# A change to a kernel

A Trainium2 kernel in raw Bass. Each change is traced through the code before it is run; then its result is given, and at the end why.

## The inputs

From the reference program:

~~~python
kernel_name = 'mk_cond_resid_d4_seqx_r8_055f47'
~~~

The reference program's inputs, by name, type and shape:

~~~text
x: float32 [8, 128, 512]
itok_B_2_6: int32 [8]
itok_B_1_7: int32 [8]
itok_B_0_23: int32 [8]
itok_Bx16_0_63: int32 [8, 16]
itok_B_207_1644: int32 [8]
L0_cond_W_gate: float32 [1376, 512]
L0_cond_W_up: float32 [1376, 512]
L0_cond_W_down: float32 [512, 1376]
L0_cond_A_gate: float32 [1, 16, 16, 512]
L0_cond_B_gate: float32 [1, 16, 1376, 16]
L0_cond_A_up: float32 [1, 16, 16, 512]
L0_cond_B_up: float32 [1, 16, 1376, 16]
L0_cond_A_down: float32 [1, 16, 16, 1376]
L0_cond_B_down: float32 [1, 16, 512, 16]
L1_cond_weight: float32 [512, 512]
L1_cond_bias: float32 [512]
L1_cond_lora_a_weights: float32 [8, 16, 512]
L1_cond_lora_b_weights: float32 [8, 512, 16]
L1_cond_scaling_factors: float32 [8]
L2_cond_W: float32 [512, 512]
L2_cond_b: float32 [512]
L2_cond_lora_As: float32 [32, 512, 16]
L2_cond_lora_Bs: float32 [32, 16, 512]
L3_cond_Wq: float32 [4096, 512]
L3_cond_Wk: float32 [1024, 512]
L3_cond_Wv: float32 [1024, 512]
L3_cond_Wo: float32 [512, 4096]
L3_cond_q_norm_w: float32 [128]
L3_cond_k_norm_w: float32 [128]
L3_cond_k_cache: float32 [64, 32, 8, 128]
L3_cond_v_cache: float32 [64, 32, 8, 128]
~~~

## The kernel

This version passes the check below. Parts that the changes do not touch are left out, as marked.

~~~python
from contextlib import ExitStack
import numpy as np
import concourse.bass as bass
from concourse import mybir
F32 = mybir.dt.float32
F32R = mybir.dt.float32r
I32 = mybir.dt.int32
ALU = mybir.AluOpType
ACT = mybir.ActivationFunctionType
AX = mybir.AxisListType
P = 128
B, S, H = 8, 128, 512
KT = H // P
R = 16
F = 1376
FT = -(-F // P)
FP = FT * P
B_TILES = ((0, 3), (3, 7), (7, 11))
BLK = 4
NT = B * S
TB = BLK * S
D, HQ, HK = 128, 32, 8
REP = HQ // HK
PAGES, PSIZE, NPP = 64, 32, 16
L = NPP * PSIZE
LT = L // P
# ... lines 27 to 30 left out
HP = G * REP
# ... lines 32 to 39 left out
PASSES = ((0, 0), (0, 1), (1, 0))
class Count:
    def __init__(self, sem, base=0):
        self.sem, self.base, self.n = sem, base, 0
# ... lines 44 to 48 left out
def build_program(nc, a):
# ... lines 50 to 53 left out
    with ctx:
        def sem(name):
            return ctx.enter_context(nc.semaphore(name))
        def tensor(scope, name, shape, dt=F32):
            return scope.enter_context(nc.sbuf_tensor(name, shape, dt))
        bank = [ctx.enter_context(nc.psum_tensor(f"bank{i}", [P, 512], F32)) for i in range(2)]
        wide = [ctx.enter_context(nc.psum_tensor(f"wide{i}", [P, 1024], F32)) for i in range(2)]
        tail = [ctx.enter_context(nc.psum_tensor(f"tail{i}", [P, 512], F32)) for i in range(2)]
        ident = tensor(ctx, "ident", [P, P])
        lane = tensor(ctx, "lane", [P, 1], I32)
# ... lines 64 to 68 left out
        pair_mask = tensor(ctx, "pair_mask", [P, BLK])
# ... lines 70 to 72 left out
        seqlens = tensor(ctx, "seqlens", [P, B], I32)
        table = tensor(ctx, "table", [P, B, LT, P // PSIZE], I32)
# ... lines 75 to 79 left out
        row_pair = tensor(ctx, "row_pair", [P, B // 2], I32)
# ... lines 81 to 83 left out
        kv_f = tensor(ctx, "kv_f", [P, B * LT])
        scale1 = tensor(ctx, "scale1", [P, 2])
        prime = tensor(ctx, "prime", [P, 20])
# ... lines 87 to 97 stand in the diff
        s_dve = sem("dve_step")
        w012 = ExitStack()
        xT = tensor(w012, "xT", [P, KT, NT])
        xh = tensor(w012, "xh", [P, 2, KT, NT], F32R)
        w_raw = tensor(w012, "w_raw012", [P, 4, H])
        wT = tensor(w012, "wT", [P, 2, 2, 2, KT, P], F32R)
        NB = [4 * (e - f) * 2 * P for f, e in B_TILES]
        with ExitStack() as gathered:
            b_raw = [tensor(gathered, f"b_raw{i}", [P, 4, n // 4]) for i, n in enumerate(NB)]
        with ExitStack() as split:
            b_hl = [tensor(split, f"b_hl{i}", [P, 4, n // 4], F32R) for i, n in enumerate(NB)]
# ... lines 109 to 117 left out
        t_hl = tensor(w012, "t_hl", [P, 2, NT], F32R)
        tm = tensor(w012, "tm", [P, 2, TB])
# ... lines 120 to 128 left out
        with ExitStack() as first:
            a_raw = tensor(first, "a_raw", [P, B, 2 * KT * R])
        with ExitStack() as ring:
            act_hl = tensor(ring, "act_hl", [P, 2, 2, TB], F32R)
# ... lines 133 to 136 left out
        bias1 = tensor(w012, "bias1", [P, KT])
        bias2 = tensor(w012, "bias2", [P, KT])
        w012.close()
        def flat(t, names):
            return t.rearrange(f"p {names} -> p ({names})")
        w_gu = flat(w_raw[:, :, :], "s h").rearrange("p (s w k c) -> p s w k c", s=2, w=2, k=KT)
# ... lines 143 to 145 left out
        th = flat(t_hl[:, :, :], "w n").rearrange("p (c i n) -> p c i n", c=2, i=2)
        rows_raw = flat(ad_raw[:, :, :], "b n")[:, 0:2 * H].rearrange("p (c h) -> p c h", c=2)
# ... lines 148 to 159 left out
        s_init = sem("out_started")
        s_bias = sem("biases_loaded")
        s_x = [sem(f"x_piece{i}_loaded") for i in range(2 * KT)]
# ... lines 163 to 168 stand in the diff
        s_araw = sem("gate_up_a_loaded")
        s_ahi = sem("gate_up_a_high_part_ready")
        s_alo = sem("gate_up_a_low_part_ready")
        s_braw = [sem(f"gate_up_b_gathered{i}") for i in range(len(B_TILES))]
        s_bpart = sem("gate_up_b_third_rounded")
        s_bhi = sem("gate_up_b_high_part_ready")
        s_blo = sem("gate_up_b_low_part_ready")
        s_ta = sem("gate_up_a_rows_full")
        s_tm = sem("gate_up_a_rows_masked")
        s_thi = sem("gate_up_a_rows_high_part_ready")
# ... lines 179 to 181 left out
        s_act = sem("act_ready")
# ... lines 183 to 187 left out
        s_wdlo = sem("down_tile_low_part_ready")
        s_acthi = sem("act_high_part_ready")
        s_actlo = sem("act_low_part_ready")
        s_d = sem("down_tile_used")
        s_rraw = [sem(f"{n}_rows_gathered") for n in ("down_b", "b1", "b2")]
        s_rhi = sem("b_rows_high_part_ready")
        s_rlo = sem("b_rows_low_part_ready")
# ... lines 195 to 200 left out
        s_tf = sem("a_rows_full")
        s_mask = sem("a_rows_masked")
        s_thih = sem("a_rows_high_part_ready")
        s_tloh = sem("a_rows_low_part_ready")
# ... lines 205 to 212 left out
        def half(c):
            return slice(c * TB, (c + 1) * TB)
# ... lines 215 to 219 left out
        def quarter(stage, h):
            return QUARTERS[(stage * KT + h) % len(QUARTERS)]
# ... lines 222 to 230 left out
        def in_samples(t):
            return t.rearrange("p (s n) -> p s n", s=BLK)
        with nc.Block() as block:
            @block.sync
            def _(sp):
                def load_x(c):
                    for k in range(KT):
                        sp.dma_start(xT[:, k, half(c)], a["x_in"][:, k, half(c)]).then_inc(s_x[c * KT + k], 16)
                def load_gate_up(j):
                    sp.dma_start(flat(w_gu[:, j % 2], "w k c"), a["w_gate_up"][j].rearrange("p w k c -> p (w k c)")).then_inc(s_wr[j % 2], 16)
                def load_down(j):
                    sp.dma_start(w_raw[:, wd_slot(j), :], a["w_down"][j]).then_inc(s_wdr[wd_slot(j)], 16)
                def adapter_of(i, count):
                    held = [sp.alloc_register(f"adapter{i}_{b}") for b in range(B)]
                    sp.load(held, adapters[0:1, i, :])
# ... lines 246 to 268 stand in the diff
                for b in range(B):
                    sp.dma_start(flat(a12_raw[1][:, b], "k r"), a["a2"][bass.ds(own[b], 1)].rearrange("o p n -> (o p) n")).then_inc(s_a12[1], 16)
                for i, name in enumerate(("w1", "w2")):
                    if i:
                        sp.wait_ge(s_d, 2 * FT)
                        sp.dma_start(normw[:, 0, :], a["L3_cond_q_norm_w"].rearrange("(o d) -> o d", o=1).to_broadcast([P, D])).then_inc(s_in, 16)
                        sp.dma_start(normw[:, 1, :], a["L3_cond_k_norm_w"].rearrange("(o d) -> o d", o=1).to_broadcast([P, D])).then_inc(s_in, 16)
                        sp.dma_start(freq[:, :], a["inv_freq"].rearrange("(o d) -> o d", o=1).to_broadcast([P, D // 2])).then_inc(s_in, 16)
                        sp.wait_ge(s_w12lo, 1)
                    else:
                        sp.wait_ge(s_wdlo, FT)
                    sp.dma_start(flat(w_raw[:, :, :], "t h"), a[name].rearrange("p k h -> p (k h)")).then_inc(s_w12[i], 16)
                sp.wait_ge(s_ropemade, 1)
                sp.dma_start(rope_scratch.rearrange("b p n -> p b n"), rope_all.rearrange("p b i j d -> p b (i j d)")).then_inc(s_ropest, 16)
                for c in range(2):
                    sp.wait_ge(s_xl, 2 * 2 * KT + (c + 1) * KT)
                    for i in range(c * BLK, (c + 1) * BLK):
                        sp.dma_start(x_scratch[i].rearrange("p (t c) -> p t c", t=2 * KT),
                                     xh[:, :, :, i * S:(i + 1) * S].rearrange("p i k c -> p (i k) c").bitcast(F32)).then_inc(s_xs, 16)
                    for i in range(c * BLK, (c + 1) * BLK):
                        sp.wait_ge(m_free[i % 2], i // 2 + 1)
                        sp.dma_start(out[i], x_tok[:, i, :]).then_inc(s_init, 16)
                sp.wait_ge(s_ropest, 16)
            @block.gpsimd
            def _(pool):
                nc.gpsimd.iota(lane[:, :], [[0, 1]], base=0, channel_multiplier=1).then_inc(s_const, 1)
                nc.gpsimd.memset(ident[:, :], 0.0).then_inc(s_const, 1)
                nc.gpsimd.memset(hot32[:, :], 1.0).then_inc(s_const, 1)
                pool.wait_ge(s_const, 3)
                nc.gpsimd.affine_select(ident[:, :], ident[:, :], [[-1, P]], ALU.not_equal, 1.0, base=0,
                                        channel_multiplier=1).then_inc(s_const, 1)
                nc.gpsimd.affine_select(hot32[:, :], hot32[:, :], [[-PSIZE, P // PSIZE]], ALU.is_ge, 0.0, base=0,
                                        channel_multiplier=1).then_inc(s_const, 1)
                pool.wait_ge(s_const, 5)
                nc.gpsimd.affine_select(hot32[:, :], hot32[:, :], [[PSIZE, P // PSIZE]], ALU.is_ge, 0.0, base=PSIZE - 1,
                                        channel_multiplier=-1).then_inc(s_const, 1)
                def gather(dst, index, src, done):
# ... lines 306 to 313 stand in the diff
                    if i == 0:
                        pool.wait_ge(s_adlo, 2)
                    else:
                        pool.wait_ge(s_rlo, i)
                    for c in range(2):
                        gather(rows_raw[:, c, :], row_half[:, i, c:c + 1], a[name], s_rraw[i])
                pool.wait_ge(s_d, 2 * FT)
                load_projections(nc, a, 0, w_raw3, wkv_raw, s_w)
# ... lines 322 to 357 stand in the diff
                    if j == B_TILES[i][0] and c == 0:
                        pe.wait_ge(s_blo, (i + 1) * (B // 2))
                    if j == 0:
                        pe.wait_ge(s_tlo, 2 * c + 2)
                    for w in range(2):
# ... lines 363 to 370 stand in the diff
                lora_a()
                main(1, 0)
                lora_b(0, 0)
# ... lines 374 to 388 left out
                def down_main(c, j):
                    n = c * FT + j
                    if c == 0:
                        pe.wait_ge(s_wdlo, j + 1)
                    pe.wait_ge(s_actlo, n + 1)
                    for h in range(KT):
                        if c and j == 0 and h >= 2:
                            pe.wait_ge(s_x1, h - 1)
                        for w_part, x_part in PASSES:
                            last = nc.tensor.matmul(quarter(c, h), wd_hl(j)[:, w_part, h * P:(h + 1) * P], act_hl[:, n % 2, x_part, :],
                                                    start=(j == 0 and w_part + x_part == 0), stop=False)
                    return last
                def down_a_rows(c, j):
# ... lines 402 to 425 stand in the diff
                        b_rows(c, h, bd_hl)
                def to_tokens(c):
                    for i in range(c * BLK, (c + 1) * BLK):
                        if i >= 2:
                            pe.wait_ge(m_free[i % 2], i // 2)
                        for k in range(KT):
                            last = nc.tensor.transpose(TOKENS[i % 2][:, k * P:(k + 1) * P], xT[:, k, i * S:(i + 1) * S], ident[:, :])
                        last.then_inc(m_full[i % 2], 1)
                pe.wait_ge(s_const, 4)
                for layer, (a_part, w_part_of, b_part) in enumerate(((a1_hl, w1_hl, b1_hl), (a2_hl, w2_hl, b2_hl))):
                    pe.wait_ge(s_a12lo, 2 * layer + 2)
                    for c in range(2):
                        stage = 2 * layer + 2 + c
                        pe.wait_ge(s_xl, (stage - 1) * KT)
                        for k in range(KT):
                            last = a_rows(c, a_part[:, c, k, :], lambda i: xh[:, i, k, half(c)], k == 0, k == KT - 1)
                        last.then_inc(s_tf, 1)
                        pe.wait_ge(s_w12lo, layer + 1)
                        for h in range(KT):
# ... lines 445 to 450 left out
                            if h >= 1:
                                if h == 1:
                                    pe.wait_ge(s_rlo, layer + 2)
                                    pe.wait_ge(s_tloh, stage + 1)
                                    b_rows(stage, 0, b_part)
                                b_rows(stage, h, b_part)
                            if stage == 5 and h == 2:
                                pe.wait_ge(s_x1, 5 * KT)
                                to_tokens(0)
                pe.wait_ge(s_x1, 6 * KT)
                to_tokens(1)
# ... lines 462 to 478 stand in the diff
                        ac.copy(xh[:, 0, k, half(c)], xT[:, k, half(c)]).then_inc(s_xhi0, 1)
                def high_gate_up(j):
# ... lines 481 to 487 stand in the diff
                    width = NB[i] // 4
# ... lines 489 to 497 stand in the diff
                        if j:
                            act_e.wait_ge(s_act, 2 * (j - 1) + c + 1)
                        ac.activation(silu[:, c, :], gate_up_place(j, c, 0), ACT.Silu).then_inc(s_si, 1)
                def high_t():
# ... lines 502 to 511 stand in the diff
                        act_e.wait_ge(s_main, FT - 1)
                    else:
                        act_e.wait_ge(s_gu, 14 if j < 9 else 2 * FT)
                    ac.copy(wd_hl(j)[:, 0, :], w_raw[:, wd_slot(j), :]).then_inc(s_wdhi, 1)
                def high_act(n):
                    c, j = divmod(n, FT)
                    act_e.wait_ge(s_act, 2 * j + c + 1)
                    if n >= 2:
                        act_e.wait_ge(s_d, n - 1)
                    else:
                        act_e.wait_ge(s_blo, len(B_STEPS))
                    ac.copy(act_hl[:, n % 2, 0, :], act[:, j, half(c)]).then_inc(s_acthi, 1)
                def high_a12(i, dst):
                    act_e.wait_ge(s_a12[i], 16 * B)
                    if i:
                        act_e.wait_ge(s_d, 2 * FT)
                    for c in range(2):
                        ac.copy(dst[:, c, :, 0:BLK * R].rearrange("p k (s r) -> p k s r", s=BLK),
                                a12_raw[i][:, c * BLK:(c + 1) * BLK].rearrange("p s k r -> p k s r")).then_inc(s_a12hi, 1)
                def high_w12(i, dst):
                    act_e.wait_ge(s_w12[i], 16)
                    act_e.wait_ge(s_d, 2 * FT if i else FT + 6)
                    ac.copy(dst[:, 0], w_raw[:, :, :]).then_inc(s_w12hi, 1)
                def high_tail(stage):
# ... lines 536 to 542 stand in the diff
                        act_e.wait_ge(s_x1, stage * KT + h + 1)
# ... lines 544 to 557 stand in the diff
                    high_b(n)
                high_t()
                for j in range(FT):
                    high_silu(j)
                    if j + 2 < FT:
                        high_gate_up(j + 2)
# ... lines 564 to 566 left out
                    if j == 4:
                        act_e.wait_ge(s_adraw, 16 * B)
                        for c in range(2):
                            ac.copy(ad_hl[:, :, c, 0:BLK * R].rearrange("p j (s r) -> p j s r", s=BLK),
                                    ad_raw[:, c * BLK:(c + 1) * BLK, :].rearrange("p s (j r) -> p j s r", r=R)).then_inc(s_adhi, 1)
# ... lines 572 to 576 left out
                for n in range(2, 2 * FT):
                    if n + 2 < FT:
                        high_down(n + 2)
# ... lines 580 to 586 stand in the diff
                    if n == FT + 3:
                        updated(0)
                    if n == FT + 5:
                        act_e.wait_ge(s_main, FT)
                        high_rows(1, b1_hl)
# ... lines 592 to 602 stand in the diff
                last.then_inc(s_sincos, 1)
                updated(2)
                high_tail(3)
                updated(3)
                high_tail(4)
                updated(4)
                high_tail(5)
                def tokens(c):
                    for i in range(c * BLK, (c + 1) * BLK, 2):
                        act_e.wait_ge(m_full[0], i // 2 + 1)
                        ac.copy(x_tok[:, i, :], TOKENS[0]).then_inc(m_free[0], 1)
# ... lines 614 to 617 left out
            def _(dve):
# ... lines 619 to 622 left out
                    dve.wait_ge(s_dve, step.value())
                def low_x0(c):
                    for k in range(KT):
# ... lines 626 to 646 stand in the diff
                    v.tensor_tensor(t_hl[2 * R:2 * 2 * R, w, half(c)], tm[2 * R:2 * 2 * R, w, :], t_hl[2 * R:2 * 2 * R, w, half(c)],
                                    ALU.subtract).then_inc(s_tlo, 1)
                def gated(j):
                    for c in range(2):
                        dve.wait_ge(s_si, 2 * j + c + 1)
                        v.tensor_tensor(act[:, j, half(c)], silu[:, c, :], gate_up_place(j, c, 1), ALU.mult).then_inc(s_act, 1)
                def low_down(j):
                    dve.wait_ge(s_wdhi, j + 1)
                    v.tensor_tensor(wd_hl(j)[:, 1, :], w_raw[:, wd_slot(j), :], wd_hl(j)[:, 0, :], ALU.subtract).then_inc(s_wdlo, 1)
                def low_act(n):
                    c, j = divmod(n, FT)
# ... lines 658 to 665 stand in the diff
                        parts = [dst[:, c, :, p * BLK * R:(p + 1) * BLK * R].rearrange("p k (s r) -> p k s r", s=BLK) for p in range(2)]
                        v.tensor_tensor(parts[1], a12_raw[i][:, c * BLK:(c + 1) * BLK].rearrange("p s k r -> p k s r"), parts[0],
                                        ALU.subtract).then_inc(s_a12lo, 1)
                def low_w12(i, dst):
                    dve.wait_ge(s_w12hi, i + 1)
                    v.tensor_tensor(dst[:, 1], w_raw[:, :, :], dst[:, 0], ALU.subtract).then_inc(s_w12lo, 1)
                def mask_tail(stage):
                    c = stage % 2
                    mask = masks[:, (0, 0, 1, 2, 3, 3)[stage], :]
                    dve.wait_ge(s_tf, stage + 1)
                    if stage >= 2:
                        dve.wait_ge(s_tloh, stage - 1)
                    v.tensor_tensor(in_samples(tm[:, c, :]), in_samples(tail[c][:, :]),
# ... lines 679 to 686 stand in the diff
                        dve.wait_ge(s_grp, stage * KT + h + 1)
                        if bias is None:
                            ins = v.tensor_tensor(xT[:, h, half(c)], quarter(stage, h), xT[:, h, half(c)], ALU.add)
                        else:
                            ins = v.scalar_tensor_tensor(xT[:, h, half(c)], quarter(stage, h), bias[:, h:h + 1], xT[:, h, half(c)], ALU.add, ALU.add)
                        ins.then_inc(s_x1, 1)
                def low_x(stage):
                    c = stage % 2
                    for h in range(KT):
                        dve.wait_ge(s_xh, stage * KT + h + 1)
                        v.tensor_tensor(xh[:, 1, h, half(c)], xT[:, h, half(c)], xh[:, 0, h, half(c)], ALU.subtract).then_inc(s_xl, 1)
                def adapter_rows():
                    dve.wait_ge(s_const, 1)
                    v.tensor_scalar(lane_part[:, 0:1], lane[:, :], R - 1, None, ALU.bitwise_and)
                    v.tensor_scalar(lane_part[:, 1:2], lane[:, :], R, None, ALU.bitwise_and)
                    then(v.tensor_scalar(lane_part[:, 2:3], lane[:, :], 2 * R, None, ALU.bitwise_and))
# ... lines 703 to 709 stand in the diff
                    v.tensor_scalar(row_pair[:, :], own_pair[:, 0, :], float(R), bits[:, 2:3], ALU.mult, ALU.add)
                    four = own_pair[:, :, :].rearrange("p i (c t) -> p i c t", t=2)
                    then(v.tensor_tensor(half_step[:, :, :], four[:, :, :, 1], four[:, :, :, 0], ALU.subtract))
# ... lines 713 to 718 stand in the diff
                    then(last)
                    for s in range(2):
                        v.tensor_scalar(pair_mask[:, 2 * s:2 * s + 2], bit_hot[:, 0, :], SCALE0, None, ALU.mult)
                        last = v.tensor_scalar(half_hot[:, 2 * s:2 * s + 2], bit_hot[:, 0, :], bit_hot[:, 1, s:s + 1], None, ALU.mult)
                    then(last)
                    v.tensor_scalar(masks[:, 0, :], half_hot[:, :], SCALE0, None, ALU.mult)
# ... lines 725 to 730 stand in the diff
                    then(last)
                    then(v.tensor_reduce(kv_f[:, :], picked[:, :, :], AX.X, ALU.add))
                    v.tensor_scalar(kv_f[:, :], kv_f[:, :], float(PSIZE), None, ALU.mult)
                    v.tensor_scalar(lane_part[:, 3:4], lane[:, :], PSIZE - 1, None, ALU.bitwise_and)
                    v.tensor_copy(seq_f[:, :], seqlens[:, :])
                    then(v.tensor_copy(lane_f[:, :], lane[:, :]))
                    then(v.tensor_copy(bits[:, 3:4], lane_part[:, 3:4]))
                    v.tensor_scalar(row_kv[:, :], kv_f[:, :], bits[:, 3:4], float(NPAIR), ALU.add, ALU.mult)
                    then(v.tensor_scalar(pos[:, :], seqlens[:, :], lane_f[:, 0:1], None, ALU.add))
# ... lines 740 to 758 left out
                def rope_tables():
# ... lines 760 to 762 left out
                    for i in range(2):
                        w1 = normw[:, i:i + 1, 0:hd].to_broadcast([P, B, hd])
                        w2 = normw[:, i:i + 1, hd:D].to_broadcast([P, B, hd])
# ... lines 766 to 769 left out
                    last.then_inc(s_ropemade, 1)
                def tokens(c):
                    for i in range(c * BLK + 1, (c + 1) * BLK, 2):
# ... lines 773 to 788 stand in the diff
                    for w in range(2):
                        mask_a_rows(c, w)
                    for w in range(2):
                        low_t(c, w)
                cache_rows()
                for j in range(FT):
# ... lines 795 to 800 left out
                    if j == 4:
                        for c in range(2):
                            dve.wait_ge(s_adhi, c + 1)
                            hi, lo = (ad_hl[:, :, c, i * BLK * R:(i + 1) * BLK * R].rearrange("p j (s r) -> p j s r", s=BLK) for i in range(2))
                            v.tensor_tensor(lo, ad_raw[:, c * BLK:(c + 1) * BLK, :].rearrange("p s (j r) -> p j s r", r=R), hi,
                                            ALU.subtract).then_inc(s_adlo, 1)
# ... lines 807 to 815 left out
                for n in range(2, 2 * FT):
                    if n + 2 < FT:
                        low_down(n + 2)
# ... lines 819 to 825 stand in the diff
                    if n == FT + 1:
                        low_tail(0)
                        update(0, None)
# ... lines 829 to 832 left out
                    if n == FT + 7:
                        low_w12(0, w1_hl)
# ... lines 835 to 846 stand in the diff
                low_x(2)
                mask_tail(3)
                low_tail(3)
                rope_tables()
                update(3, bias1)
                low_x(3)
                mask_tail(4)
                low_tail(4)
# ... lines 855 to 862 left out
        build_attention(nc, a, ctx, tensor, sem, bank, wide, tail, ident, seq_f, table, row_kv, prime, w_raw3, wkv_raw, pr, s_w, s_ropest, s_xs, s_init, x_scratch, rope_scratch, out)
# ... lines 864 to 869 left out
def build_attention(nc, a, ctx, tensor, sem, bank, wide, tail, ident, seq_f, table, row_kv, prime, w_raw3, wkv_raw, pr, s_w, s_ropest, s_xs, s_init, x_scratch, rope_scratch, out):
# ... lines 871 to 958 left out
    def weight_jobs():
        for t in (*range(REP), *range(HP, NWJ), *range(REP, HP)):
            raw, dst, c = (w_raw, wqT, t) if t < HP else (wkv_raw, wkvT, t - HP)
# ... lines 962 to 975 left out
        pair = NPAIR - 1
# ... lines 977 to 990 left out
    with nc.Block() as block:
# ... lines 992 to 1105 left out
        def _(pe):
            def turn(pair, b, before, front, back, extra, projected, ahead):
# ... lines 1108 to 1113 left out
                PASSES = ((0, 0), (0, 1), (1, 0))
# ... lines 1115 to 1276 left out
        def _(act):
            ac = nc.scalar
# ... lines 1279 to 1374 left out
        def _(dve):
            v = nc.vector
            half = D // 2
# ... lines 1378 to 1546 left out
~~~

## The check

Each version is built for the chip and then run in the instruction-level simulator with its race detector on. The run must end, and the outputs must be finite and agree with the reference within bounds. A version can fail by a data race, a semaphore race, a deadlock, NaN or inf, wrong values, a read of memory that it has not written, or a refusal by the build. The simulator fills memory that was never written with NaN and refuses most reads of bytes that still belong to an earlier tile.

## Change 1, to the kernel above

~~~diff
--- before.py
+++ after.py
@@ -87,11 +87,12 @@
         seq_f = tensor(ctx, "seq_f", [P, B])
         with ExitStack() as before_act:
             tensor(before_act, "before_a_hl", [P, 5 * NT])
-            a_hl = tensor(before_act, "a_hl", [P, 2, 2 * KT, B // 2, 3, 2 * R], F32R)
+            a_hl = tensor(before_act, "a_hl", [P, 2 * KT, B // 2, 4, 2 * R], F32R)
         arena = tensor(ctx, "arena", [P, FT * NT])
         act = arena[:, :].rearrange("p (j n) -> p j n", j=FT)
         s_const = sem("constants_made")
-        s_small = sem("small_loaded")
+        s_small = sem("adapters_loaded")
+        s_cache = sem("lengths_and_table_loaded")
         s_rows = sem("rows_ready")
         s_kvrows = sem("cache_rows_ready")
         s_scale = sem("scale_gathered")
@@ -163,6 +164,8 @@
         s_xhi0 = sem("x_high_part_ready")
         s_xlo0 = sem("x_low_part_ready")
         s_wr = [sem(f"gate_up_tile_loaded{i}") for i in range(2)]
+        s_wup = sem("first_up_tile_loaded")
+        s_warm = sem("scalar_engine_began")
         s_whi0 = sem("gate_up_tile_high_part_ready")
         s_wlo0 = sem("gate_up_tile_low_part_ready")
         s_main = sem("gate_up_tile_used")
@@ -246,23 +249,32 @@
                     return [sp.snap(r, donate=True, min_val=0, max_val=count - 1) for r in held]
                 load_x(0)
                 load_x(1)
-                sp.wait_ge(s_small, 16 * 5)
+                sp.wait_ge(s_small, 16 * 3)
                 own = adapter_of(0, R)
                 for b in range(B):
                     sp.dma_start(a_raw[:, b, :], a["a_gate_up"][bass.ds(own[b], 1)].rearrange("o p n -> (o p) n")).then_inc(s_araw, 16)
+                load_gate_up(1)
+                sp.dma_start(seqlens[:, :], a["itok_B_207_1644"].rearrange("(o b) -> o b", o=1).to_broadcast([P, B])).then_inc(s_cache, 16)
+                sp.dma_start(table[:, :, :, :].rearrange("p b t g -> p (b t g)"),
+                             a["itok_Bx16_0_63"].rearrange("(o b) n -> o (b n)", o=1).to_broadcast([P, B * NPP])).then_inc(s_cache, 16)
+                sp.dma_start(bias1[:, :], a["L1_cond_bias"].rearrange("(t p) -> p t", p=P), allow_slow_non_contiguous=True).then_inc(s_bias, 16)
+                sp.dma_start(bias2[:, :], a["L2_cond_b"].rearrange("(t p) -> p t", p=P), allow_slow_non_contiguous=True).then_inc(s_bias, 16)
                 for b in range(B):
                     sp.dma_start(ad_raw[:, b, :], a["a_down"][bass.ds(own[b], 1)].rearrange("o p n -> (o p) n")).then_inc(s_adraw, 16)
                 for j in range(2, FT):
-                    sp.wait_ge(s_wlo0, j - 1)
+                    sp.wait_ge(s_wlo0, 2 * (j - 1))
                     load_gate_up(j)
                 for j in range(4):
-                    sp.wait_ge(s_wlo0, FT - 1 + j // 2)
+                    sp.wait_ge(s_wlo0, 2 * (FT - 1 + j // 2))
+                    load_down(j)
+                for j in range(4, 7):
+                    sp.wait_ge(s_wdlo, j - 3)
                     load_down(j)
                 own = adapter_of(1, 8)
                 sp.wait_ge(s_act, 2 * FT)
                 for b in range(B):
                     sp.dma_start(flat(a12_raw[0][:, b], "k r"), a["a1"][bass.ds(own[b], 1)].rearrange("o p n -> (o p) n")).then_inc(s_a12[0], 16)
-                for j in range(4, FT):
+                for j in range(7, FT):
                     sp.wait_ge(s_wdlo, j - 3)
                     load_down(j)
                 own = adapter_of(2, 32)
@@ -306,8 +318,10 @@
                     nc.gpsimd.indirect_dma_start(
                         dst, None, src, bass.IndirectOffsetOnAxis(ap=index, axis=0)).then_inc(done, 16)
                 pool.wait_ge(s_rows, 1)
+                pool.wait_ge(s_x[2 * KT - 1], 16)
                 for i, q in B_STEPS:
-                    gather(b_raw[i][0:3 * 2 * R, q, :], row_pair[0:3 * 2 * R, q:q + 1], a[f"b_gate_up{i}"], s_braw[i])
+                    gather(b_raw[i][:, q, :], row_pair[:, q:q + 1], a[f"b_gate_up{i}"], s_braw[i])
+                pool.wait_ge(s_warm, 1)
                 for c in range(2):
                     gather(scale1[:, c:c + 1], slot_half[:, c:c + 1], a["L1_cond_scaling_factors"].rearrange("(a o) -> a o", o=1), s_scale)
                 for i, name in enumerate(("b_down", "b1", "b2")):
@@ -322,36 +336,37 @@
             @block.tensor
             def _(pe):
                 def main(j, c):
-                    if c == 0:
-                        pe.wait_ge(s_wlo0, j + 1)
                     if j >= 2:
                         pe.wait_ge(s_act, 2 * (j - 2) + c + 1)
                     elif j == 1:
                         pe.wait_ge(s_tm, 2 * c + 2)
                     for n in range(2 * KT):
-                        if j == 0:
-                            k, w = n // 2, n % 2
-                            if w == 0:
-                                pe.wait_ge(s_xlo0, c * KT + k + 1)
-                        else:
-                            w, k = n // KT, n % KT
+                        w, k = n // KT, n % KT
+                        if c == k == 0:
+                            pe.wait_ge(s_wlo0, 2 * j + w + 1)
+                        if j == 0 and w == 0:
+                            pe.wait_ge(s_xlo0, c * KT + k + 1)
                         for w_part, x_part in PASSES:
                             last = nc.tensor.matmul(gate_up_place(j, c, w), wT[:, j % 2, w, w_part, k, :], xh[:, x_part, k, half(c)],
                                                     start=(k == 0 and w_part + x_part == 0), stop=False)
                     if c == 1:
                         last.then_inc(s_main, 1)
                 def lora_a():
-                    pe.wait_ge(s_alo, 3)
+                    pe.wait_ge(s_ahi, 3)
+                    pe.wait_ge(s_alo, 1)
                     for c in range(2):
                         for w in range(2):
                             for q in range(2):
                                 pair = 2 * c + q
+                                out = wide[c][:, (2 * w + q) * 2 * S:(2 * w + q + 1) * 2 * S]
+                                tokens = slice(pair * 2 * S, (pair + 1) * 2 * S)
+                                a_part = a_hl[:, w * KT:(w + 1) * KT, pair].rearrange("p k t m -> p k (t m)")
                                 for k in range(KT):
-                                    for w_part, x_part in PASSES:
-                                        last = nc.tensor.matmul(wide[c][0:3 * 2 * R, (2 * w + q) * 2 * S:(2 * w + q + 1) * 2 * S],
-                                                                a_hl[:, w_part, w * KT + k, pair].rearrange("p t m -> p (t m)"),
-                                                                xh[:, x_part, k, pair * 2 * S:(pair + 1) * 2 * S],
-                                                                start=(k == 0 and w_part + x_part == 0), stop=(k == KT - 1 and w_part == 1))
+                                    if k == KT - 1:
+                                        nc.tensor.matmul(out[0:4 * R, :], a_part[:, k, 0:4 * R], xh[:, 1, k, tokens], start=False, stop=False)
+                                    last = nc.tensor.matmul(out, a_part[:, k, :], xh[:, 0, k, tokens], start=(k == 0), stop=(k == KT - 1))
+                                    if k < KT - 1:
+                                        nc.tensor.matmul(out[0:4 * R, :], a_part[:, k, 0:4 * R], xh[:, 1, k, tokens], start=False, stop=False)
                             last.then_inc(s_ta, 1)
                 def lora_b(j, c):
                     i, tile = b_chunk(j)
@@ -363,8 +378,8 @@
                         for q in range(2):
                             pair = 2 * c + q
                             last = nc.tensor.matmul(gate_up_place(j, c, w)[:, q * 2 * S:(q + 1) * 2 * S],
-                                                    b_hl[i][0:3 * 2 * R, pair, (2 * tile + w) * P:(2 * tile + w + 1) * P],
-                                                    t_hl[0:3 * 2 * R, w, pair * 2 * S:(pair + 1) * 2 * S], start=False, stop=(q == 1))
+                                                    b_hl[i][:, pair, (2 * tile + w) * P:(2 * tile + w + 1) * P],
+                                                    t_hl[:, w, pair * 2 * S:(pair + 1) * 2 * S], start=False, stop=(q == 1))
                     last.then_inc(s_gu, 1)
                 main(0, 0)
                 main(0, 1)
@@ -402,24 +417,24 @@
                     return a_rows(c, ad_hl[:, j, c, :], lambda i: act_hl[:, (c * FT + j) % 2, i, :], j == 0, j == FT - 1)
                 def b_rows(stage, h, b):
                     c = stage % 2
-                    for w_part, t_part in PASSES:
-                        last = nc.tensor.matmul(quarter(stage, h), b[:, c, w_part, h * P:(h + 1) * P], th[:, c, t_part, :],
-                                                start=False, stop=(w_part == 1))
+                    for part in range(2):
+                        last = nc.tensor.matmul(quarter(stage, h), b[:, c, part, h * P:(h + 1) * P], th[:, c, part, :],
+                                                start=False, stop=(part == 1))
                     last.then_inc(s_grp, 1)
                 pe.wait_ge(s_adlo, 2)
                 for c in range(2):
                     for j in range(FT):
-                        if j == FT - 1:
-                            if c == 0:
-                                pe.wait_ge(s_wdlo, j + 1)
-                            pe.wait_ge(s_actlo, c * FT + j + 1)
-                            down_a_rows(c, j).then_inc(s_tf, 1)
-                            down_main(c, j).then_inc(s_d, 1)
-                        else:
-                            down_main(c, j)
-                            if c == j == 0:
-                                pe.wait_ge(s_act, 2 * FT)
-                            down_a_rows(c, j).then_inc(s_d, 1)
+                        if j == FT - 2:
+                            for i in (j, j + 1):
+                                pe.wait_ge(s_actlo, c * FT + i + 1)
+                                last = down_a_rows(c, i)
+                            last.then_inc(s_tf, 1)
+                        down = down_main(c, j)
+                        if c == j == 0:
+                            pe.wait_ge(s_act, 2 * FT)
+                        if j < FT - 2:
+                            down = down_a_rows(c, j)
+                        down.then_inc(s_d, 1)
                     pe.wait_ge(s_rlo, 1)
                     pe.wait_ge(s_tloh, c + 1)
                     for h in range(KT):
@@ -462,17 +477,12 @@
             @block.scalar
             def _(act_e):
                 ac = nc.scalar
-                def load_gate_up(j):
-                    act_e.dma_start(flat(w_gu[:, j % 2], "w k c"), a["w_gate_up"][j].rearrange("p w k c -> p (w k c)")).then_inc(s_wr[j % 2], 16)
                 for i, n in enumerate(("itok_B_2_6", "itok_B_1_7", "itok_B_0_23")):
                     act_e.dma_start(adapters[:, i, :], a[n].rearrange("(o b) -> o b", o=1).to_broadcast([P, B])).then_inc(s_small, 16)
-                load_gate_up(0)
-                act_e.dma_start(seqlens[:, :], a["itok_B_207_1644"].rearrange("(o b) -> o b", o=1).to_broadcast([P, B])).then_inc(s_small, 16)
-                act_e.dma_start(table[:, :, :, :].rearrange("p b t g -> p (b t g)"),
-                                a["itok_Bx16_0_63"].rearrange("(o b) n -> o (b n)", o=1).to_broadcast([P, B * NPP])).then_inc(s_small, 16)
-                load_gate_up(1)
-                act_e.dma_start(bias1[:, :], a["L1_cond_bias"].rearrange("(t p) -> p t", p=P), allow_slow_non_contiguous=True).then_inc(s_bias, 16)
-                act_e.dma_start(bias2[:, :], a["L2_cond_b"].rearrange("(t p) -> p t", p=P), allow_slow_non_contiguous=True).then_inc(s_bias, 16)
+                act_e.dma_start(flat(w_gu[:, 0, 0], "k c"), a["w_gate_up"][0, :, 0].rearrange("p k c -> p (k c)")).then_inc(s_wr[0], 16)
+                act_e.dma_start(flat(w_gu[:, 0, 1], "k c"), a["w_gate_up"][0, :, 1].rearrange("p k c -> p (k c)")).then_inc(s_wup, 16)
+                act_e.wait_ge(s_const, 1)
+                ac.copy(scale1[:, 0:1], lane[:, :]).then_inc(s_warm, 1)
                 def high_x(c):
                     for k in range(KT):
                         act_e.wait_ge(s_x[c * KT + k], 16)
@@ -481,7 +491,7 @@
                     act_e.wait_ge(s_wr[j % 2], 16 * (j // 2 + 1))
                     if j >= 2:
                         act_e.wait_ge(s_main, j - 1)
-                    ac.copy(wT[:, j % 2, :, 0, :, :], w_gu[:, j % 2]).then_inc(s_whi0, 1)
+                    ac.copy(wT[:, j % 2, :, 0, :, :], w_gu[:, j % 2]).then_inc(s_whi0, 2)
                 def high_b(n):
                     i, q = B_STEPS[n]
                     act_e.wait_ge(s_braw[i], 16 * (B // 2))
@@ -489,9 +499,10 @@
                     if n >= 2:
                         act_e.wait_ge(s_blo, n - 1)
                     else:
-                        act_e.wait_ge(s_alo, 3)
-                    ac.copy(flat(act_hl[2 * 2 * R:3 * 2 * R, n % 2], "i n")[:, 0:width], b_raw[i][2 * 2 * R:3 * 2 * R, q, :]).then_inc(s_bpart, 1)
-                    ac.copy(b_hl[i][0:2 * 2 * R, q, :], b_raw[i][0:2 * 2 * R, q, :]).then_inc(s_bhi, 1)
+                        act_e.wait_ge(s_ahi, 3)
+                        act_e.wait_ge(s_alo, 1)
+                    ac.copy(flat(act_hl[6 * R:8 * R, n % 2], "i n")[:, 0:width], b_raw[i][6 * R:8 * R, q, :]).then_inc(s_bpart, 1)
+                    ac.copy(b_hl[i][0:6 * R, q, :], b_raw[i][0:6 * R, q, :]).then_inc(s_bhi, 1)
                 def high_silu(j):
                     for c in range(2):
                         act_e.wait_ge(s_gu, 2 * j + c + 1)
@@ -502,10 +513,11 @@
                     for c in range(2):
                         for w in range(2):
                             act_e.wait_ge(s_tm, 2 * c + w + 1)
-                            ac.copy(t_hl[0:3 * 2 * R, w, half(c)], tm[0:3 * 2 * R, w, :]).then_inc(s_thi, 1)
+                            ac.copy(t_hl[:, w, half(c)], tm[:, w, :]).then_inc(s_thi, 1)
                 def high_rows(i, dst):
                     act_e.wait_ge(s_rraw[i], 32)
                     ac.copy(dst[:, :, 0, :], rows_raw[:, :, :]).then_inc(s_rhi, 1)
+                    ac.copy(dst[4 * R:8 * R, :, 1, :], rows_raw[4 * R:8 * R, :, :]).then_inc(s_rhi, 1)
                 def high_down(j):
                     act_e.wait_ge(s_wdr[wd_slot(j)], 16 * (j // 4 + 1) if j >= 2 else 16)
                     if j < 2:
@@ -536,7 +548,8 @@
                     act_e.wait_ge(s_mask, stage + 1)
                     if stage >= 2:
                         act_e.wait_ge(s_grp, (stage - 1) * KT)
-                    ac.copy(th[:, stage % 2, 0, :], tm[:, stage % 2, :]).then_inc(s_thih, 1)
+                    ac.copy(th[0:4 * R, stage % 2, 0, :], tm[0:4 * R, stage % 2, :]).then_inc(s_thih, 1)
+                    ac.copy(th[:, stage % 2, 1, :], tm[:, stage % 2, :]).then_inc(s_thih, 1)
                 def updated(stage):
                     c = stage % 2
                     for h in range(KT):
@@ -544,14 +557,17 @@
                         if h == 0:
                             act_e.wait_ge(s_grp, (stage + 1) * KT)
                         ac.copy(xh[:, 0, h, half(c)], xT[:, h, half(c)]).then_inc(s_xh, 1)
+                act_e.wait_ge(s_wr[0], 16)
+                ac.copy(wT[:, 0, 0, 0, :, :], w_gu[:, 0, 0]).then_inc(s_whi0, 1)
                 high_x(0)
-                high_gate_up(0)
+                act_e.wait_ge(s_wup, 16)
+                ac.copy(wT[:, 0, 1, 0, :, :], w_gu[:, 0, 1]).then_inc(s_whi0, 1)
                 high_x(1)
                 high_gate_up(1)
                 act_e.wait_ge(s_araw, 16 * B)
-                for rep in range(3):
+                for part in (0, 1, 3):
                     for q in range(B // 2):
-                        last = ac.copy(a_hl[:, 0, :, q, rep, :].rearrange("p n (b r) -> p n b r", b=2),
+                        last = ac.copy(a_hl[:, :, q, part, :].rearrange("p n (b r) -> p n b r", b=2),
                                        a_raw[:, 2 * q:2 * q + 2, :].rearrange("p b (n r) -> p n b r", r=R))
                     last.then_inc(s_ahi, 1)
                 for n in range(4):
@@ -580,7 +596,7 @@
                     high_act(n)
                     if n == 4:
                         high_rows(0, bd_hl)
-                    if n == 6:
+                    if n == 10:
                         high_a12(0, a1_hl)
                     if n == FT + 1:
                         high_tail(0)
@@ -592,11 +608,11 @@
                     if n == FT + 7:
                         high_w12(0, w1_hl)
                 high_tail(1)
+                high_tail(2)
                 updated(1)
                 high_a12(1, a2_hl)
                 high_w12(1, w2_hl)
                 high_rows(2, b2_hl)
-                high_tail(2)
                 act_e.wait_ge(s_trig, 1)
                 for i in range(2):
                     last = ac.activation(trig_out[:, i, :, :], trig_in[:, i, :, :], ACT.Sin)
@@ -626,21 +642,24 @@
                         dve.wait_ge(s_xhi0, c * KT + k + 1)
                         v.tensor_tensor(xh[:, 1, k, half(c)], xT[:, k, half(c)], xh[:, 0, k, half(c)], ALU.subtract).then_inc(s_xlo0, 1)
                 def low_gate_up(j):
-                    dve.wait_ge(s_whi0, j + 1)
-                    v.tensor_tensor(wT[:, j % 2, :, 1, :, :], w_gu[:, j % 2], wT[:, j % 2, :, 0, :, :], ALU.subtract).then_inc(s_wlo0, 1)
+                    dve.wait_ge(s_whi0, 2 * j + 2)
+                    v.tensor_tensor(wT[:, j % 2, :, 1, :, :], w_gu[:, j % 2], wT[:, j % 2, :, 0, :, :], ALU.subtract).then_inc(s_wlo0, 2)
+                def low_first(w):
+                    dve.wait_ge(s_whi0, w + 1)
+                    v.tensor_tensor(wT[:, 0, w, 1, :, :], w_gu[:, 0, w], wT[:, 0, w, 0, :, :], ALU.subtract).then_inc(s_wlo0, 1)
                 def low_b(n):
                     i, q = B_STEPS[n]
                     width = NB[i] // 4
                     dve.wait_ge(s_bpart, n + 1)
                     dve.wait_ge(s_bhi, n + 1)
-                    v.tensor_tensor(b_hl[i][2 * 2 * R:3 * 2 * R, q, :], b_raw[i][2 * 2 * R:3 * 2 * R, q, :],
-                                    flat(act_hl[2 * 2 * R:3 * 2 * R, n % 2], "i n")[:, 0:width], ALU.subtract).then_inc(s_blo, 1)
+                    v.tensor_tensor(b_hl[i][6 * R:8 * R, q, :], b_raw[i][6 * R:8 * R, q, :],
+                                    flat(act_hl[6 * R:8 * R, n % 2], "i n")[:, 0:width], ALU.subtract).then_inc(s_blo, 1)
                 def mask_a_rows(c, w):
                     dve.wait_ge(s_ta, 2 * c + w + 1)
                     if c:
                         dve.wait_ge(s_tlo, w + 1)
-                    v.tensor_tensor(in_samples(tm[0:3 * 2 * R, w, :]), in_samples(wide[c][0:3 * 2 * R, w * TB:(w + 1) * TB]),
-                                    pair_mask[0:3 * 2 * R, :].rearrange("p (s o) -> p s o", o=1).to_broadcast([3 * 2 * R, BLK, S]),
+                    v.tensor_tensor(in_samples(tm[:, w, :]), in_samples(wide[c][:, w * TB:(w + 1) * TB]),
+                                    pair_mask[:, :].rearrange("p (s o) -> p s o", o=1).to_broadcast([P, BLK, S]),
                                     ALU.mult).then_inc(s_tm, 1)
                 def low_t(c, w):
                     dve.wait_ge(s_thi, 2 * c + w + 1)
@@ -658,8 +677,8 @@
                     dve.wait_ge(s_acthi, n + 1)
                     v.tensor_tensor(act_hl[:, n % 2, 1, :], act[:, j, half(c)], act_hl[:, n % 2, 0, :], ALU.subtract).then_inc(s_actlo, 1)
                 def low_rows(i, dst):
-                    dve.wait_ge(s_rhi, i + 1)
-                    v.tensor_tensor(dst[:, :, 1, :], rows_raw[:, :, :], dst[:, :, 0, :], ALU.subtract).then_inc(s_rlo, 1)
+                    dve.wait_ge(s_rhi, 2 * i + 2)
+                    v.tensor_tensor(dst[0:4 * R, :, 1, :], rows_raw[0:4 * R, :, :], dst[0:4 * R, :, 0, :], ALU.subtract).then_inc(s_rlo, 1)
                 def low_a12(i, dst):
                     for c in range(2):
                         dve.wait_ge(s_a12hi, 2 * i + c + 1)
@@ -679,8 +698,8 @@
                                     mask.rearrange("p (s o) -> p s o", o=1).to_broadcast([P, BLK, S]), ALU.mult).then_inc(s_mask, 1)
                 def low_tail(stage):
                     c = stage % 2
-                    dve.wait_ge(s_thih, stage + 1)
-                    v.tensor_tensor(th[:, c, 1, :], tm[:, c, :], th[:, c, 0, :], ALU.subtract).then_inc(s_tloh, 1)
+                    dve.wait_ge(s_thih, 2 * stage + 2)
+                    v.tensor_tensor(th[4 * R:8 * R, c, 0, :], tm[0:4 * R, c, :], th[0:4 * R, c, 0, :], ALU.subtract).then_inc(s_tloh, 1)
                 def update(stage, bias):
                     c = stage % 2
                     for h in range(KT):
@@ -703,7 +722,7 @@
                     v.tensor_scalar(bits[:, 0:1], lane_part[:, 1:2], 1.0 / R, None, ALU.mult)
                     v.tensor_scalar(bits[:, 1:2], lane_part[:, 2:3], 1.0 / (2 * R), None, ALU.mult)
                     v.tensor_copy(bits[:, 2:3], lane_part[:, 0:1])
-                    dve.wait_ge(s_small, 16 * 5)
+                    dve.wait_ge(s_small, 16 * 3)
                     two = adapters[:, :, :].rearrange("p i (q t) -> p i q t", t=2)
                     then(v.tensor_tensor(pair_step[:, :, :], two[:, :, :, 1], two[:, :, :, 0], ALU.subtract))
                     then(v.scalar_tensor_tensor(own_pair[:, :, :], pair_step[:, :, :], bits[:, 0:1], two[:, :, :, 0], ALU.mult, ALU.add))
@@ -713,6 +732,7 @@
                     then(v.scalar_tensor_tensor(own_half[:, :, :], half_step[:, :, :], bits[:, 1:2], four[:, :, :, 0], ALU.mult, ALU.add))
                     v.tensor_scalar(row_half[:, :, :], own_half[:, :, :], float(R), bits[:, 2:3], ALU.mult, ALU.add)
                     v.tensor_copy(slot_half[:, :], own_half[:, 1, :]).then_inc(s_rows, 1)
+                def row_masks():
                     for i in range(2):
                         v.tensor_copy(bit_hot[:, i, 1:2], bits[:, i:i + 1])
                         last = v.tensor_scalar(bit_hot[:, i, 0:1], bits[:, i:i + 1], -1.0, 1.0, ALU.mult, ALU.add)
@@ -725,6 +745,7 @@
                     v.tensor_scalar(masks[:, 3, :], half_hot[:, :], SCALE2, None, ALU.mult)
                 def cache_rows():
                     dve.wait_ge(s_const, 6)
+                    dve.wait_ge(s_cache, 32)
                     for g in range(P // PSIZE):
                         last = v.tensor_scalar(picked[:, :, g], table[:, :, :, g].rearrange("p b t -> p (b t)"),
                                                hot32[:, g:g + 1], None, ALU.mult)
@@ -773,16 +794,17 @@
                         dve.wait_ge(m_full[1], i // 2 + 1)
                         v.tensor_copy(x_tok[:, i, :], TOKENS[1]).then_inc(m_free[1], 1)
                 adapter_rows()
+                low_first(0)
                 low_x0(0)
-                low_gate_up(0)
+                low_first(1)
                 low_x0(1)
                 low_gate_up(1)
-                for rep in range(3):
-                    dve.wait_ge(s_ahi, rep + 1)
-                    for q in range(B // 2):
-                        hi, lo = (a_hl[:, i, :, q, rep, :].rearrange("p n (b r) -> p n b r", b=2) for i in range(2))
-                        last = v.tensor_tensor(lo, a_raw[:, 2 * q:2 * q + 2, :].rearrange("p b (n r) -> p n b r", r=R), hi, ALU.subtract)
-                    last.then_inc(s_alo, 1)
+                row_masks()
+                dve.wait_ge(s_ahi, 1)
+                for q in range(B // 2):
+                    hi, lo = (a_hl[:, :, q, part, :].rearrange("p n (b r) -> p n b r", b=2) for part in (0, 2))
+                    last = v.tensor_tensor(lo, a_raw[:, 2 * q:2 * q + 2, :].rearrange("p b (n r) -> p n b r", r=R), hi, ALU.subtract)
+                last.then_inc(s_alo, 1)
                 for n in range(4):
                     low_b(n)
                 for c in range(2):
@@ -819,7 +841,7 @@
                     low_act(n)
                     if n == 4:
                         low_rows(0, bd_hl)
-                    if n == 6:
+                    if n == 10:
                         low_a12(0, a1_hl)
                     if n == FT:
                         mask_tail(0)
@@ -835,12 +857,12 @@
                 mask_tail(1)
                 low_tail(1)
                 update(1, None)
+                mask_tail(2)
+                low_tail(2)
                 low_x(1)
                 low_a12(1, a2_hl)
-                mask_tail(2)
                 low_w12(1, w2_hl)
                 low_rows(2, b2_hl)
-                low_tail(2)
                 angles()
                 dve.wait_ge(s_bias, 32)
                 update(2, bias1)
~~~

### Trace

1. Hunks in order.
   - `a_hl` becomes `[P, 8, 4, 4, 32]`; `s_small` is renamed and `s_cache`, `s_wup`, `s_warm` are added.
   - SP takes the cache loads, the biases and `load_gate_up(1)`, doubles its `s_wlo0` counts, and moves `load_down(4..6)` earlier.
   - Pool gathers all 128 rows of `b_raw`, with waits on `s_x[7]` and `s_warm`.
   - PE: `main` runs w-major, `lora_a` and `lora_b` use 128 rows, `b_rows` uses two passes, and the `down_a_rows` order changes near FT-1.
   - ACT: split first tile, warm copy, `a_hl` parts (0, 1, 3), split rows and tail copies, `high_a12(0)` at n=10, `high_tail(2)` earlier.
   - DVE: the mirror of these, with `row_masks` split off.

2. `a_hl` space. It holds 8·4·4·32 = 4096 elements after a 5120-element spacer, ending at 9216. The arena has 11·1024 = 11264. It covers act tiles 5 to 8, which `gated(5)` and later write, long after `lora_a`.

3. First tile counts. ACT increments `s_whi0` to 1 (gate), 2 (up), then by 2 per tile. `low_first(w)` waits w+1 and `low_gate_up(1)` waits 4, as counted. `s_wlo0` goes 1, 2, 4, ..., 22.
   - SP for j=2 waits 2, so both halves of slot 0 are consumed. At j=6 it waits 10, which is tile 4 done. At j=10 it waits 18, which is tile 8 done. `load_down` waits 20 and 22, and 22 is the final total.
   - PE waits 2j+w+1. For j=0 that is 1 or 2, and for j=10 it is 21 or 22.
   - `s_wr[0]` gets 16 from the gate half and 32 after tile 2, matching `16 * (j // 2 + 1)`. The up half has its own `s_wup`.

4. Is `then_inc(s_whi0, 2)` on a compute instruction legal? The Trainium skill's overview says compute semaphores increment by 1, in contrast to 16 for DMA. Nothing printed shows the builder refusing 2. All increments of each semaphore come from one engine and the sums are consistent. This stays a residual doubt rather than a fault.

5. `main` order. For j=0 the w=0 pass waits `s_xlo0` for each k, and w=1 then reads x parts already waited for. Each place is 512 columns, a whole bank, so a start at w=1 does not clear the w=0 bits if the places are separate banks. The old code interleaved them, with both groups open, and needed that too.

6. `lora_a` values. Parts are hi, hi, lo, hi. The full matmul with x_hi reaches rows 0:128, and the x_lo matmul reaches rows 0:64.
   - Rows 0:64 hold a_hi(x_hi+x_lo) twice, rows 64:96 hold a_lo·x_hi, and rows 96:128 hold a_hi·x_hi.
   - At k=0 the full matmul has start, so its bits are set before the partial one adds. At k=3 the partial comes first and the full one carries stop. q=1 starts in the same bank only after q=0 finished.
   - `low_t` turns rows 32:64 into the low part of t. `b_hl` holds b_hi in 0:96 and b_lo in 96:128. The sum is b_hi·t_hi + b_hi·t_lo + b_hi·t2 + b_lo·t, which is the three-pass product apart from second-order terms.

7. Who writes rows 96:128? `b_raw` comes from the full gather, whose `row_pair` and `pair_mask` are computed on all lanes. `tm` and `t_hl` are written in full. `b_hl` 0:96 comes from the ACT copy and 96:128 from DVE. If `b_hl` shares bytes with `b_raw`, as the two closed stacks suggest, ACT touches only 0:96 in place and DVE subtracts the temporary in `act_hl[96:128]` from 96:128 in place. Width is at most 4·256 = 1024, which fits the 1024 flat columns.

8. `a_hl` ordering. `s_ahi` reaches 3 and DVE needs only part 0 (`s_ahi` 1). PE waits `s_ahi` 3 and `s_alo` 1. `high_b` has the same pair before it writes over what may be `a_raw`. Closed.

9. Warm copy. `scale1[:, 0:1]` is written from `lane` after `s_const` 1, and the gather into `scale1` follows `pool.wait_ge(s_warm, 1)`. ACT needs only the Pool iota, issued before Pool waits, so there is no cycle. The int32 input is read as a value to convert, and the result is overwritten.

10. `s_small` has three loads, and both printed waits say 48. `s_cache` has two loads and waits 32, before `table` and `seqlens` are read. `s_bias` still totals 32. `row_masks` fills `pair_mask` before `mask_a_rows`, with `then(last)` between.

11. Down loop. At job m=9 PE waits `s_actlo` 11 before job 9 increments `s_d`. `high_act(10)` waits `s_d` 9, which jobs 0 to 8 give. For c=1, job 20 waits `s_actlo` 22 and `high_act(21)` waits `s_d` 20, given by jobs 0 to 19. Both act slots are live together, 9%2 and 10%2, so nothing is overwritten. A-row start and stop remain at j=0 and j=10. `mask_tail(0)` at n=11 needs `s_tf` 1, available at job 9.

12. SP move. `load_down(4..6)` waits `s_wdlo` 1, 2, 3. Those need downs 0 to 2, already loaded, plus `s_main` and `s_gu` on ACT. None needs a later SP load. The a1 load feeds `high_a12(0)` at n=10, later than before. Placement of `a12_raw` is in left-out lines.

13. `b_rows` in two parts. Part 0 is b_hi[0:64]·t_hi plus b_hi[64:128]·t_lo, because DVE writes `th[4R:8R, c, 0]` from rows 0:64. Part 1 is b_lo[0:64]·t_hi plus b_hi[64:128]·t2_hi. Upper rows of b and of the masks repeat the lower ones (the lane bits used are below 64), so the sum is right.

14. Legality and order of `low_tail`. Both inputs start at partition 0 and the output at 64, with 64 partitions, so the two SBUF inputs share a quadrant. It waits 2·stage+2, so both ACT reads of `tm` finish before `mask_tail(stage+2)`, which waits `s_tloh`. PE's `s_tloh` wait covers both engines' writes. For rows, `s_rhi` 2i+2 covers both copies, and Pool refills only after `s_rlo`.

15. Earlier `high_tail(2)`. It needs `s_mask` 3, hence `s_tf` 3. PE reaches that after stage 1 `b_rows`, with `s_xl` 4 and `s_a12lo` 2, neither depending on `updated(1)`. DVE's `update(1)` needs `s_grp` 5 to 8, which follow `s_tloh` 2 from the earlier tails. Stage 3 wants `s_xl` 8, produced after `low_tail(2)`. No cycle appears. The overwrite of `th` c=0 waits `s_grp` 4.

16. Weighing. No fault was found. The riskiest new access is the shifted write `th[4R:8R, c, 0]`, closed by `dve.wait_ge(s_thih, 2 * stage + 2)`. What remains is the increment by 2 and left-out aliasing. The version is expected to pass.

Verdict before the run: it passes the check (chance of passing: 83 in 100).

### Result

The version passed the check. It also gave the right result on a Trainium2 chip.

## Why change 1 passed

A near version failed with a data race:

~~~text
RaceCondition: Single-core race (core 0)
WRITE(act_hl) without proper synchronization with prior op READ(a_raw) which is Activation instruction #26, but this WRITE is only synchronized with Activation instructions through #21.
Prior Instruction I-1868 : ACT TensorCopy out=[dt.float32r@a_hl_set+96:[[4096, 128], [512, 8], [1, 32]]] in=[dt.float32@a_raw_set:[[1024, 128], [16, 8], [128, 2], [1, 16]]] 
Current Instruction I-1874 : ACT TensorCopy wait:S[gate_up_a_low_part_ready]>=1 out=[dt.float32r@act_hl_set+196608:[[2048, 32], [1, 768]]] in=[dt.float32@b_raw0_set+294912:[[3072, 32], [1, 768]]]  update:S[gate_up_b_third_rounded]++1
~~~

From that version to this one:

~~~diff
--- before.py
+++ after.py
@@ -500,4 +500,5 @@
                         act_e.wait_ge(s_blo, n - 1)
                     else:
+                        act_e.wait_ge(s_ahi, 3)
                         act_e.wait_ge(s_alo, 1)
                     ac.copy(flat(act_hl[6 * R:8 * R, n % 2], "i n")[:, 0:width], b_raw[i][6 * R:8 * R, q, :]).then_inc(s_bpart, 1)
~~~

The easiest place to break is `high_b` for `n < 2`, which writes `act_hl`. The printed stacks `first` and `ring` open one after the other, so `act_hl` starts on the bytes of `a_raw`. ACT reads `a_raw` in twelve copies, four for each part in `(0, 1, 3)`. DVE makes the low part from part 0 alone, after `dve.wait_ge(s_ahi, 1)`.

`s_alo` at 1 therefore shows only that the four part 0 copies are complete. The near version waited on that alone. Its message says the WRITE is synchronized through Activation #21, which by count is the last part 0 copy. The prior READ, #26, writes `a_hl_set+96`: three blocks of 32, so part 3 with `q` = 0.

The added `act_e.wait_ge(s_ahi, 3)` comes after the increments of all three groups, so every ACT read of `a_raw` is complete. `act_e.wait_ge(s_alo, 1)` is still needed for the DVE reads.

The deciding rule comes from the message: the checker wants a completion wait even between two ACT instructions. The Trainium skill's TensorE page calls the ScalarE queue strict FIFO. Whether the near version would harm a chip was not run.

The trace in hindsight. The forecast was right. Step 8 decided it: it gave the pair `s_ahi` 3 and `s_alo` 1 in front of the write over `a_raw`, with DVE needing part 0 only. It did not say what the first wait adds: completion of ACT's own reads for parts 1 and 3. Step 16 named the shifted `th` write as riskiest; the near run points to step 8's place instead.

The result settles step 4's doubt: the increments by 2 build and run, on the chip too. Steps 7 and 8 left the overlaps open ("as the two closed stacks suggest", "may be"); the message confirms that `act_hl` and `a_raw` overlap. Step 12 left the place of `a12_raw` to unprinted lines.

To carry over. When one engine copies a buffer in several groups and another engine's semaphore answers only the first group, check that whatever overwrites the buffer also waits for the last group, even if the same engine does the overwriting.
